# A change to a kernel

A Trainium2 kernel in Tile for eight cores. Each change is traced through the code before it is run; then its result is given, and at the end why.

## The inputs

From the reference program:

~~~python
kernel_name = 'mk_conv_attn_hybrid_d2_conv_nhwc1024_r4_ac42e3'
~~~

The reference program's inputs, by name, type and shape, before any split over the cores:

~~~text
x: bfloat16 [16, 16, 16, 256]
L0_conv_t: bfloat16 [16]
L0_conv_weights1: bfloat16 [16, 16, 16, 2]
L0_conv_ke_weights: bfloat16 [4, 8, 32]
L0_conv_ke_bias: bfloat16 [1, 1, 32]
L1_attn_W_q: bfloat16 [256, 256]
L1_attn_W_k: bfloat16 [256, 256]
L1_attn_W_v: bfloat16 [256, 256]
L1_attn_W_o: bfloat16 [256, 256]
L1_ffn_router_w: bfloat16 [256, 8]
L1_ffn_w_fc: bfloat16 [8, 256, 1024]
L1_ffn_w_proj: bfloat16 [8, 1024, 256]
~~~

## The kernel

This version passes the check below.

~~~python
import math
import ml_dtypes
import numpy as np
import concourse.bass as bass
import concourse.tile as tile
from concourse import mybir
from concourse.replica_groups import (
    PhysicalAddress,
    get_dma_mask_from_physical,
    logical_to_physical_core_id,
)
W = 96
FILL = {}
F32 = mybir.dt.float32
BF16 = mybir.dt.bfloat16
ALU = mybir.AluOpType
AF = mybir.ActivationFunctionType
AX = mybir.AxisListType
NEG = -1.0e30
class _WarmPE:
    def __init__(self, nc):
        self.nc, self.n, self.zero, self.spare = nc, 0, None, None
    def fill(self):
        cols = FILL.get(self.n, 0) if self.spare is not None else 0
        while cols > 0:
            c = min(cols, 128)
            self.nc.tensor.matmul(self.spare[:, 0:c], self.zero[:, 0:128], self.zero[:, 0:c], start=True, stop=True)
            cols -= c
        self.n += 1
    def matmul(self, *args, **kw):
        self.fill()
        return self.nc.tensor.matmul(*args, **kw)
    def transpose(self, *args, **kw):
        self.fill()
        return self.nc.tensor.transpose(*args, **kw)
def input_shard_spec():
    return {"x": (("core_a", "core_b", "hbm"), None, None, None)}
def _consts():
    P = 128
    l = np.arange(256)
    m = np.arange(16)
    ang = 2 * np.pi * np.outer(l, m) / 256.0
    F = np.concatenate([np.cos(ang), -np.sin(ang)], axis=1)
    sc = np.where(m == 0, 1.0, 2.0) / 256.0
    Gr = (np.cos(ang) * sc).T
    Gi = (-np.sin(ang) * sc).T
    Gi[0] = 0.0
    G = np.concatenate([Gr, Gi], axis=0)
    q = np.arange(P)
    cmask = np.concatenate([np.zeros((P, P)), np.where(q[None, :] <= q[:, None], 0.0, NEG)], axis=1)
    tri = (q[:, None] < q[None, :]).astype(np.float64)
    Fp = F.reshape(2, P, 32).transpose(1, 0, 2).reshape(P, 64)
    Gz = np.zeros((P, 4, 256))
    for g in range(4):
        Gz[32 * g:32 * g + 32, g] = G
    GT = np.tile(G.reshape(32, 2, P).transpose(2, 1, 0), (1, 1, 4)).reshape(P, 256)
    gb = (q[:, None] // 32 == np.arange(4)[None, :])
    Gz = Gz.reshape(P, 1024)
    io = np.tile(np.arange(1, W + 1)[None, :], (P, 1))
    ca = np.concatenate([np.eye(P), Fp], axis=1).astype(ml_dtypes.bfloat16)
    cb = np.concatenate([Gz, cmask, tri, np.ones((P, P)), GT, io], axis=1).astype(ml_dtypes.bfloat16)
    gm = (q[:, None] // 8 == q[None, :] // 8) / 8.0
    half = 16
    fr = np.exp(np.float32(-math.log(10000.0)) * np.arange(half, dtype=np.float32) / np.float32(half)).astype(np.float32)
    ct = np.zeros((32, 3))
    ct[:, 0] = np.concatenate([fr, fr])
    ct[:, 1] = np.concatenate([np.zeros(16), np.full(16, 0.25)])
    ct[:, 2] = np.concatenate([np.zeros(16), np.full(16, np.pi / 2)])
    em = np.zeros((P, 16))
    k = np.arange(32)
    em[:32] = (k[:, None] // 8 == np.arange(16)[None, :] % 4)
    tm = ((q[:, None] // 16) % 4 == np.arange(4)[None, :])
    e8 = np.tile(np.arange(8)[None, :], (P, 1))
    cf = np.concatenate([gm, em, tm, e8, gb], axis=1).astype(np.float32)
    return ca, cb, cf, ct.astype(np.float32)
def kernel(tc, ins, outs):
    nc = tc.nc
    P = 128
    can, cbn, cfn, ctn = _consts()
    ca_d = nc.inline_tensor(can, name="cst_a")
    cb_d = nc.inline_tensor(cbn, name="cst_b")
    cf_d = nc.inline_tensor(cfn, name="cst_f")
    ct_d = nc.inline_tensor(ctn, name="cst_t")
    out = outs[0]
    PE = mybir.EngineType.PE
    from contextlib import ExitStack, nullcontext
    with ExitStack() as st:
        cp = st.enter_context(tc.sbuf_pool(name="cp", bufs=1))
        wp = st.enter_context(tc.sbuf_pool(name="wp", bufs=1))
        sp = st.enter_context(tc.sbuf_pool(name="sp", bufs=2))
        s3 = st.enter_context(tc.sbuf_pool(name="s3", bufs=3))
        ps = st.enter_context(tc.psum_pool(name="ps", bufs=2))
        pz = st.enter_context(tc.psum_pool(name="pz", bufs=1))
        pe = _WarmPE(nc)
        def psum(tag, shape, dt, name):
            return (ps if tag in "abh" else pz).tile(shape, dt, name=name, tag=tag)
        x = []
        xv = ins["x"].rearrange("b t i c -> (b t i) c").rearrange("(n p) c -> p n c", p=P)
        def load(eng, shape, dt, src, name, pool=cp):
            t = pool.tile(shape, dt, name=name)
            eng.dma_start(out=t[:], in_=src)
            return t
        xa = load(nc.sync, [P, 2, 2, 256], BF16, xv.rearrange("p (b n) c -> p b n c", b=2), "xa")
        x = [xa[:, 0], xa[:, 1]]
        ca = load(nc.sync, [P, can.shape[1]], BF16, ca_d[:, :], "ca")
        tb = load(nc.sync, [32, 16], BF16, ins["L0_conv_t"][:].partition_broadcast(32), "tb")
        ct = load(nc.sync, [32, 3], F32, ct_d[:, :], "ct")
        w8 = cp.tile([P, 16, 16, 2], BF16, name="w8")
        nc.sync.dma_start(out=w8[:].rearrange("p o x r -> p (o x r)"),
                          in_=ins["L0_conv_weights1"].rearrange("i o x r -> i (o x r)").partition_broadcast(8))
        cf = load(nc.sync, [P, cfn.shape[1]], F32, cf_d[:, :], "cf")
        keb = load(nc.sync, [32, 32], BF16, ins["L0_conv_ke_weights"].rearrange("h c m -> (h c) m"), "keb")
        kbb = load(nc.sync, [P, 32], BF16,
                   ins["L0_conv_ke_bias"].rearrange("a b m -> (a b m)").partition_broadcast(P), "kbb")
        Wqk = {}
        for nm in ("o", "q", "k", "v"):
            Wqk[nm] = load(nc.gpsimd, [P, 2, 256], BF16, ins["L1_attn_W_" + nm].rearrange("(k p) d -> p k d", p=P), "W" + nm)
        Rb = load(nc.sync, [P, 2, 8], BF16, ins["L1_ffn_router_w"].rearrange("(k p) e -> p k e", p=P), "Rb")
        cb = load(nc.sync, [P, cbn.shape[1]], BF16, cb_d[:, :], "cb")
        wfa = wp.tile([P, 8, 2, 1024], BF16, name="wfa")
        wpa = wp.tile([P, 8, 8, 256], BF16, name="wpa")
        for e in range(8):
            nc.sync.dma_start(out=wfa[:, e], in_=ins["L1_ffn_w_fc"][e].rearrange("(k p) f -> p k f", p=P))
            nc.sync.dma_start(out=wpa[:, e], in_=ins["L1_ffn_w_proj"][e].rearrange("(k p) d -> p k d", p=P))
        wfc = [wfa[:, e] for e in range(8)]
        wpj = [wpa[:, e] for e in range(8)]
        ident = ca[:, 0:128]
        Fm = ca[:, 128:192].rearrange("p (k m) -> p k m", k=2)
        Gz = cb[:, 0:1024].rearrange("p (g l) -> p g l", g=4)
        cmask = cb[:, 1024:1280]
        tri = cb[:, 1280:1408]
        ones = cb[:, 1408:1536]
        GT = cb[:, 1536:1792].rearrange("p (k m) -> p k m", k=2)
        iota1 = cb[:, 1792:1792 + W]
        gm = cf[:, 0:128]
        em = cf[0:32, 128:144]
        tm = cf[:, 144:148]
        e8 = cf[:, 148:156]
        gb = cf[:, 156:160]
        freq, ph4, phs = ct[:, 0:1], ct[:, 1:2], ct[:, 2:3]
        wz = cp.tile([P, 256], BF16, name="wz")
        mh = cp.tile([P, 4], F32, name="mh")
        E = cp.tile([32, 16], F32, name="E")
        wt = cp.tile([P, 2, 16, 2], F32, name="wt")
        WBD = cp.tile([P, 32, 4, 16], BF16, name="WBD")
        WBA = cp.tile([P, 16, 4, 16], BF16, name="WBA")
        ab8 = cp.tile([P, 16, 16], BF16, name="ab8")
        awb = cp.tile([P, 2, 16], BF16, name="awb")
        rn = cp.tile([P, 16, 2], F32, name="rn")
        def timestep():
            v = nc.vector
            a_ = cp.tile([32, 16], F32, name="a_")
            u_ = cp.tile([32, 16], F32, name="u_")
            r_ = cp.tile([32, 16], F32, name="r_")
            v.tensor_scalar(a_[:], tb[:], freq, None, ALU.mult)
            yield
            v.tensor_scalar(u_[:], a_[:], 1.0 / (2 * math.pi), ph4, ALU.mult, ALU.add)
            yield
            MAGIC = 12582912.0
            v.tensor_scalar(u_[:], u_[:], MAGIC, None, ALU.add)
            yield
            v.tensor_scalar(u_[:], u_[:], MAGIC, None, ALU.subtract)
            yield
            C1 = 6.28125
            C2 = float(np.float32(np.round((2 * math.pi - C1) * 2**21) / 2**21))
            C3 = 2 * math.pi - C1 - C2
            src = a_
            for c in (C1, C2, C3):
                v.scalar_tensor_tensor(r_[:], u_[:], -c, src[:], ALU.mult, ALU.add)
                src = r_
                yield
            v.tensor_scalar(r_[:], r_[:], phs, 3.1415925, ALU.add, ALU.min)
            yield
            v.tensor_scalar(r_[:], r_[:], -3.1415925, None, ALU.max)
            nc.scalar.activation(E[:], r_[:], AF.Sin)
        kef = cp.tile([32, 32], F32, name="kef")
        def conv_weights():
            Em = cp.tile([32, 16, 16], F32, name="Em")
            nc.vector.tensor_tensor(Em[:], E[:].unsqueeze(2).to_broadcast([32, 16, 16]),
                                    em.unsqueeze(1).to_broadcast([32, 16, 16]), ALU.mult)
            pt = psum("h", [P, 2, 32], F32, "pt")
            for h in range(2):
                pe.matmul(pt[:, h, :], Em[:].rearrange("k t i -> k (t i)")[:, h * 128:(h + 1) * 128], kef[:],
                                 start=True, stop=True)
            return pt
        def conv_weights2(pt):
            nc.vector.tensor_tensor(wt[:].rearrange("p h x r -> p h (x r)"), pt[:],
                                    kbb[:].unsqueeze(1).to_broadcast([P, 2, 32]), ALU.add)
        w8r = w8[:].rearrange("p o x r -> p (x r) o")
        def expand(t):
            if t == 1:
                nc.scalar.activation(WBD[:, :, t, :], w8r, AF.Copy, scale=tm[:, t:t + 1])
            else:
                nc.vector.tensor_scalar(WBD[:, :, t, :], w8r, tm[:, t:t + 1], None, ALU.mult)
        a8 = cp.tile([P, 16, 16], F32, name="a8")
        sq8 = cp.tile([P, 16, 16, 2], F32, name="sq8")
        def abs_weights():
            nc.scalar.activation(sq8[:], w8[:], AF.Square)
        def abs_weights2():
            nc.gpsimd.tensor_tensor(a8[:], sq8[:, :, :, 0], sq8[:, :, :, 1], ALU.add)
        def expand_abs():
            for t in range(4):
                nc.vector.tensor_scalar(WBA[:, :, t, :], ab8[:], tm[:, t:t + 1], None, ALU.mult)
        def conv_norm():
            sq = cp.tile([P, 2, 16, 2], F32, name="sq")
            nc.vector.tensor_tensor(sq[:], wt[:], wt[:], ALU.mult)
            aw = cp.tile([P, 2, 16], F32, name="aw")
            nc.vector.tensor_tensor(aw[:], sq[:, :, :, 0], sq[:, :, :, 1], ALU.add)
            nc.scalar.activation(awb[:], aw[:], AF.Sqrt)
            nc.scalar.preload_act_table(AF.Exp)
        def conv_norm2():
            pn = psum("h", [P, 16, 2], F32, "pn")
            for xx in range(16):
                for g in range(2):
                    r = slice(64 * g, 64 * g + 64)
                    pe.matmul(pn[r, xx, :], WBA[r, xx].rearrange("p t o -> p (t o)"), awb[r, :, xx],
                                     start=True, stop=True)
            nc.vector.tensor_scalar(rn[:], pn[:], 1e-12, 1.0, ALU.add, ALU.max)
            nc.vector.reciprocal(rn[:], rn[:])
        WoT = cp.tile([P, 2, 256], BF16, name="WoT")
        A = cp.tile([P, 2, 256], BF16, name="A")
        B = cp.tile([P, 2, 264], BF16, name="B")
        Rc = cp.tile([P, 2, 8], F32, name="Rc")
        Rhl = cp.tile([P, 2, 16], BF16, name="Rhl")
        GRhl = cp.tile([P, 4, 16], BF16, name="GRhl")
        Rf = cp.tile([P, 2, 8], F32, name="Rf")
        def router_a():
            pR = psum("h", [P, 8], F32, "pR")
            for k in range(2):
                pe.matmul(pR[:], ones, Rb[:, k, :], start=(k == 0), stop=(k == 1))
            return pR
        def router_b(pR):
            for k in range(2):
                nc.vector.scalar_tensor_tensor(Rc[:, k, :], pR[:], -1.0 / 256, Rf[:, k, :], ALU.mult, ALU.add)
            nc.vector.tensor_copy(Rhl[:, :, 0:8], Rc[:])
            nc.vector.tensor_tensor(Rhl[:, :, 8:16], Rc[:], Rhl[:, :, 0:8], ALU.subtract)
        def router_c():
            pGR = psum("h", [P, 8], F32, "pGR")
            i = 0
            for h in range(2):
                for k in range(2):
                    pe.matmul(pGR[:], GT[:, k, :], Rhl[:, k, 8 * h:8 * h + 8], start=(i == 0), stop=(i == 3))
                    i += 1
            pWR = psum("b", [P, 2, 16], F32, "pWR")
            for ek in range(2):
                for dk in range(2):
                    pe.matmul(pWR[:, ek, :], Wqk["o"][:, dk, ek * 128:(ek + 1) * 128], Rhl[:, dk, :],
                                     start=(dk == 0), stop=(dk == 1))
            return pGR, pWR
        WR = cp.tile([P, 2, 8], F32, name="WR")
        GR = cp.tile([P, 4, 8], F32, name="GR")
        wrh = cp.tile([P, 2, 8], F32, name="wrh")
        WRhl = cp.tile([P, 2, 2, 8], BF16, name="WRhl")
        def router_d(pGR, pWR):
            nc.vector.tensor_copy(wrh[:], pWR[:, :, 0:8])
            gbb = gb.unsqueeze(2).to_broadcast([P, 4, 8])
            nc.vector.tensor_tensor(GR[:], pGR[:].unsqueeze(1).to_broadcast([P, 4, 8]), gbb, ALU.mult)
            nc.vector.tensor_tensor(WR[:], pWR[:, :, 8:16], wrh[:], ALU.add)
            nc.vector.tensor_copy(GRhl[:, :, 0:8], GR[:])
            nc.vector.tensor_tensor(GRhl[:, :, 8:16], GR[:], GRhl[:, :, 0:8], ALU.subtract)
            nc.vector.tensor_copy(WRhl[:, 0], WR[:])
            nc.vector.tensor_tensor(WRhl[:, 1], WR[:], WRhl[:, 0], ALU.subtract)
        def router_e():
            pBR = psum("h", [P, 2, 8], F32, "pBR")
            for dk in range(2):
                i = 0
                for h in range(2):
                    for ek in range(2):
                        pe.matmul(pBR[:, dk, :], Wqk["v"][:, ek, dk * 128:(dk + 1) * 128], WRhl[:, h, ek, :],
                                         start=(i == 0), stop=(i == 3))
                        i += 1
            nc.vector.tensor_copy(B[:, :, 256:264], pBR[:])
        def weight_products0():
            pw = psum("h", [P, 2, 256], BF16, "pw")
            for ek in range(2):
                for dk in range(2):
                    pe.transpose(pw[:, dk, ek * 128:(ek + 1) * 128], Wqk["o"][:, ek, dk * 128:(dk + 1) * 128], ident)
            nc.scalar.copy(WoT[:], pw[:])
        def weight_products1():
            pA = psum("h", [P, 2, 256], F32, "pA")
            for dk in range(2):
                for ek in range(2):
                    pe.matmul(pA[:, dk, :], Wqk["q"][:, ek, dk * 128:(dk + 1) * 128], Wqk["k"][:, ek, :],
                                     start=(ek == 0), stop=(ek == 1))
            nc.scalar.activation(A[:], pA[:], AF.Copy, scale=1.0 / 16)
        def weight_products2():
            pB = psum("h", [P, 2, 256], F32, "pB")
            for dk in range(2):
                for ek in range(2):
                    pe.matmul(pB[:, dk, :], Wqk["v"][:, ek, dk * 128:(dk + 1) * 128], WoT[:, ek, :],
                                     start=(ek == 0), stop=(ek == 1))
            nc.scalar.copy(B[:, :, 0:256], pB[:])
        xT = cp.tile([P, 2, 2, 256], BF16, name="xT")
        def conv_px():
            pxs = []
            for b in range(2):
                px = psum("ab"[b], [P, 2, 256], BF16, "px")
                for k in range(2):
                    for n in range(2):
                        pe.transpose(px[:, k, n * 128:(n + 1) * 128], x[b][:, n, k * 128:(k + 1) * 128], ident)
                pxs.append(px)
            return pxs
        def conv_front(pxs, fill):
            gst = cp.tile([P, 2, 2, 2], F32, name="gst")
            bs = cp.tile([P, 2, 2, 6], F32, name="bs")
            for b in range(2):
                for k in range(2):
                    nc.vector.bn_stats(bs[:, b, k, :], pxs[b][:, k, :])
                nc.scalar.copy(xT[:, b], pxs[b][:])
            for b in range(2):
                for k in range(2):
                    nc.vector.bn_aggr(gst[:, b, k, :], bs[:, b, k, :])
                    fill()
            gs4 = gst[:].rearrange("p b k s -> p (b k) s")
            g2 = cp.tile([P, 4], F32, name="g2")
            nc.vector.tensor_tensor(g2[:], gs4[:, :, 0], gs4[:, :, 0], ALU.mult)
            fill()
            nc.vector.tensor_tensor(gs4[:, :, 1], gs4[:, :, 1], g2[:], ALU.add)
            for _ in range(5):
                fill()
            return gs4
        def conv_pg(gs4):
            pg = psum("g", [P, 4, 2], F32, "pg")
            pe.matmul(pg[:].rearrange("p a b -> p (a b)"), gm, gs4.rearrange("p a b -> p (a b)"),
                             start=True, stop=True)
            return pg
        def conv_front2(pg, fill):
            gs = cp.tile([P, 4, 2], F32, name="gs")
            nc.vector.tensor_copy(gs[:], pg[:])
            gv = cp.tile([P, 4], F32, name="gv")
            nc.vector.tensor_tensor(gv[:], gs[:, :, 0], gs[:, :, 0], ALU.mult)
            nc.vector.scalar_tensor_tensor(gv[:], gs[:, :, 1], 1e-5, gv[:], ALU.add, ALU.subtract)
            grs = cp.tile([P, 4], F32, name="grs")
            nc.gpsimd.tensor_tensor(grs[:], gv[:], mh[:], ALU.pow)
            nm = cp.tile([P, 2, 4], BF16, name="nm")
            nc.vector.tensor_scalar(nm[:, 0, :], gs[:, :, 0], -1.0, None, ALU.mult)
            nc.vector.scalar_tensor_tensor(nm[:, 1, :], gs[:, :, 0], -1.0, nm[:, 0, :], ALU.mult, ALU.subtract)
            fill()
            Fs = cp.tile([P, 2, 2, 32], BF16, name="Fs")
            for b in range(2):
                nc.vector.tensor_tensor(Fs[:, b], Fm, grs[:, 2 * b:2 * b + 2].unsqueeze(2).to_broadcast([P, 2, 32]),
                                        ALU.mult)
            return nm, Fs
        def conv_mid(nm, Fs):
            pf = psum("g", [P, 2, 2, 2, 16], F32, "pf")
            for b in range(2):
                first = True
                for j in range(2):
                    for k in range(2):
                        pe.matmul(pf[:, b].rearrange("p n r x -> p n (r x)"),
                                         nm[:, j, 2 * b + k:2 * b + k + 1].to_broadcast([P, P]),
                                         Fs[:, b, k, :].unsqueeze(1).to_broadcast([P, 2, 32]),
                                         start=(first and b == 0), stop=False, skip_group_check=True)
                        first = False
                for n in range(2):
                    for k in range(2):
                        pe.matmul(pf[:, b, n].rearrange("p r x -> p (r x)"), xT[:, b, k, n * 128:(n + 1) * 128],
                                         Fs[:, b, k, :], start=False, stop=(k == 1), skip_group_check=True)
            return pf
        Z = cp.tile([P, 16, 3, 2, 2], BF16, name="Z")
        def conv_mid2(pf):
            t1 = cp.tile([P, 2, 2, 2, 16], F32, name="t1")
            t2 = cp.tile([P, 2, 2, 2, 16], F32, name="t2")
            wre = wt[:, :, :, 0].unsqueeze(2).to_broadcast([P, 2, 2, 16])
            wim = wt[:, :, :, 1].unsqueeze(2).to_broadcast([P, 2, 2, 16])
            for b in range(2):
                nc.vector.tensor_tensor(t1[:, b], pf[:, b], wre, ALU.mult)
                nc.vector.tensor_tensor(t2[:, b], pf[:, b], wim, ALU.mult)
            zv = Z[:].rearrange("p x c b h -> p c b h x")
            nc.vector.tensor_tensor(zv[:, 1], t1[:, :, :, 0, :], t2[:, :, :, 1, :], ALU.subtract)
            nc.vector.tensor_tensor(zv[:, 2], t1[:, :, :, 1, :], t2[:, :, :, 0, :], ALU.add)
            nc.vector.scalar_tensor_tensor(zv[:, 0], t1[:, :, :, 1, :], -1.0, t2[:, :, :, 0, :], ALU.mult, ALU.subtract)
        def conv_mix(po):
            for xx in range(16):
                for ri in range(2):
                    for g in range(2):
                        r = slice(64 * g, 64 * g + 64)
                        pe.matmul(po[r, xx], WBD[r, 2 * xx + ri].rearrange("p t o -> p (t o)"),
                                         Z[r, xx, 1 - ri:3 - ri].rearrange("p c b h -> p (c b h)"),
                                         start=(ri == 0), stop=(ri == 1))
        def conv_back(po):
            OF = cp.tile([P, 2, 2, 2, 16], BF16, name="OF")
            pov = po[:].rearrange("p x (r b h) -> p b h r x", r=2, b=2)
            rnb = rn[:].rearrange("p x h -> p h x").unsqueeze(2).to_broadcast([P, 2, 2, 16])
            for b in range(2):
                nc.vector.tensor_tensor(OF[:, b], pov[:, b], rnb, ALU.mult)
            yield
            pot = psum("g", [P, P], BF16, "pot")
            pe.transpose(pot[:], OF[:].rearrange("p b h r x -> p (b h r x)"), ident)
            OFT = cp.tile([P, P], BF16, name="OFT")
            nc.vector.tensor_copy(OFT[:], pot[:])
            pc = {}
            for b in range(2):
                pc[b] = [psum("ab"[b], [P, 256], F32, "pc") for n in range(2)]
                for n in range(2):
                    pe.matmul(pc[b][n][:], ident, x[b][:, n, :], start=True, stop=False)
            yield
            for b in range(2):
                for n in range(2):
                    pe.matmul(pc[b][n][:], OFT[:], Gz[:, 2 * b + n, :], start=False, stop=True)
            yield pc, OFT
        def token_logits(OFT):
            tl = psum("g", [P, 4, 8], F32, "tlp")
            for g in range(4):
                b, n = divmod(g, 2)
                for k in range(2):
                    for h in range(2):
                        pe.matmul(tl[:, g, :], xT[:, b, k, n * 128:(n + 1) * 128], Rhl[:, k, 8 * h:8 * h + 8],
                                         start=(k == 0 and h == 0), stop=False)
                for h in range(2):
                    pe.matmul(tl[:, g, :], OFT[:], GRhl[:, g, 8 * h:8 * h + 8], start=False, stop=(h == 1))
            t = cp.tile([P, 2, 2, 8], F32, name="tl")
            nc.scalar.copy(t[:].rearrange("p b n e -> p (b n) e"), tl[:])
            return t
        def ln_stats(src, rs_out, nm):
            mv = cp.tile([P, 2, 2], F32, name="mv" + nm)
            bs = sp.tile([P, 2, 6], F32, name="bs2")
            for n in range(2):
                nc.vector.bn_stats(bs[:, n, :], src[n])
            for n in range(2):
                nc.vector.bn_aggr(mv[:, n, :], bs[:, n, :])
            ve = cp.tile([P, 2], F32, name="ve" + nm)
            nc.vector.tensor_scalar(ve[:], mv[:, :, 1], 1e-5, None, ALU.add)
            nc.gpsimd.tensor_tensor(rs_out[:], ve[:], mh[:, 0:2], ALU.pow)
            return mv
        def ln_apply(src, dst, mv, rs, nm):
            nmr = cp.tile([P, 1], F32, name="nmr" + nm)
            nc.vector.scalar_tensor_tensor(nmr[:], mv[:, 1, 0:1], -1.0, rs[:, 1:2], ALU.mult, ALU.mult)
            nc.vector.tensor_scalar(dst[:, 0, :], src[0], mv[:, 0, 0:1], rs[:, 0:1], ALU.subtract, ALU.mult)
            nc.scalar.activation(dst[:, 1, :], src[1], AF.Identity, bias=nmr[:], scale=rs[:, 1:2])
        T2s, lgs, Ms = {}, {}, {}
        def mask(b, pS):
            if b:
                both = psum("g", [P, 384], F32, "pS")
            for qt in (1, 0):
                kv = 128 * (qt + 1)
                pS[qt] = both[:, 256 - 256 * qt:384 - 128 * qt] if b else psum("h", [P, 256], F32, "pS")
                pe.matmul(pS[qt][:, :kv], ident, cmask[:, 256 - kv:256], start=(b == 0 or qt == 1), stop=False,
                          skip_group_check=True)
        def attn_stage(b, pc, tl):
            tg = "ab"[b]
            xn = cp.tile([P, 2, 256], BF16, name=f"xn{b}")
            rs1 = cp.tile([P, 2], F32, name=f"rs1{b}")
            src = [t[:] for t in pc]
            mv = ln_stats(src, rs1, f"1{b}")
            yield
            ln_apply(src, xn, mv, rs1, f"1{b}")
            T1 = cp.tile([P, 2, 256], F32, name=f"T1{b}")
            for n in range(2):
                nc.scalar.copy(T1[:, n, :], pc[n][:])
            xnT = cp.tile([P, 2, 256], BF16, name=f"xnT{b}")
            yield
            pxt = psum("h" if b == 0 else "acc", [P, 2, 256], BF16, "pxt")
            for n in range(2):
                if n:
                    yield
                for k in range(2):
                    pe.transpose(pxt[:, k, n * 128:(n + 1) * 128], xn[:, n, k * 128:(k + 1) * 128], ident)
            nc.vector.tensor_copy(xnT[:], pxt[:])
            pS, V = {}, cp.tile([P, 2, 264], BF16, name=f"V{b}")
            mask(b, pS)
            yield
            uT = cp.tile([P, 2, 256], BF16, name=f"uT{b}")
            pu = [psum(tg, [P, 256], F32, "pu") for _ in range(2)]
            for dk in range(2):
                for k in range(2):
                    pe.matmul(pu[dk][:], A[:, k, dk * 128:(dk + 1) * 128], xnT[:, k, :],
                                     start=(k == 0), stop=(k == 1))
            nc.scalar.copy(uT[:, 0, :], pu[0][:])
            nc.scalar.copy(uT[:, 1, :], pu[1][:])
            yield
            def values(n):
                pv = psum(tg, [P, 264], F32, "pv")
                for k in range(2):
                    pe.matmul(pv[:], xnT[:, k, n * 128:(n + 1) * 128], B[:, k, :],
                                     start=(k == 0), stop=(k == 1))
                nc.scalar.copy(V[:, n, :], pv[:])
            values(0)
            for qt in (1, 0):
                kv = 128 * (qt + 1)
                for k in range(2):
                    pe.matmul(pS[qt][:, :kv], uT[:, k, qt * 128:(qt + 1) * 128],
                                     xnT[:, k, :kv], start=False, stop=(k == 1), skip_group_check=True)
            values(1)
            yield
            T2 = cp.tile([P, 2, 256], F32, name=f"T2{b}")
            lg = cp.tile([P, 2, 8], F32, name=f"lg{b}")
            nmx, pr, sm, rsm, prT, pO = {}, {}, {}, {}, {}, {}
            for qt in (1, 0):
                kv = 128 * (qt + 1)
                nmx[qt] = sp.tile([P, 1], F32, name="nmx")
                nc.vector.tensor_reduce(nmx[qt][:], pS[qt][:, :kv], AX.X, ALU.max, negate=True)
                pr[qt] = sp.tile([P, 256], BF16, name="pr")
                sm[qt] = sp.tile([P, 1], F32, name="sm")
                exps[b] = nc.scalar.activation(pr[qt][:, :kv], pS[qt][:, :kv], AF.Exp, bias=nmx[qt][:],
                                               accum_out=sm[qt][:])
            yield
            for qt in (1, 0):
                kv = 128 * (qt + 1)
                rsm[qt] = sp.tile([P, 1], F32, name="rsm")
                nc.vector.reciprocal(rsm[qt][:], sm[qt][:])
                pT = psum(tg, [P, 256], BF16, "pT")
                for kt in range(qt + 1):
                    pe.transpose(pT[:, kt * 128:(kt + 1) * 128], pr[qt][:, kt * 128:(kt + 1) * 128], ident)
                prT[qt] = sp.tile([P, 256], BF16, name="prT")
                (nc.scalar.copy if qt else nc.vector.tensor_copy)(prT[qt][:, :kv], pT[:, :kv])
            yield
            for qt in (1, 0):
                pO[qt] = psum("h" if b == 0 else "bg"[qt], [P, 264], F32, "pO")
                for kt in range(qt + 1):
                    pe.matmul(pO[qt][:], prT[qt][:, kt * 128:(kt + 1) * 128], V[:, kt, :],
                                     start=(kt == 0), stop=(kt == qt))
                nc.vector.scalar_tensor_tensor(lg[:, qt, :], pO[qt][:, 256:264], rsm[qt][:], tls[0][:, b, qt, :], ALU.mult, ALU.add)
                nc.vector.scalar_tensor_tensor(T2[:, qt, :], pO[qt][:, 0:256], rsm[qt][:], T1[:, qt, :], ALU.mult, ALU.add)
            T2s[b], lgs[b] = T2, lg
            yield
        exps, tls, Cs, wss, Ps = {}, {}, {}, {}, {}
        def route_stage(b):
            tg = "ab"[b]
            T2, lg = T2s[b], lgs[b]
            top = cp.tile([P, 2, 8], F32, name=f"top{b}")
            tix = cp.tile([P, 2, 8], mybir.dt.uint32, name=f"tix{b}")
            for n in (1, 0):
                nc.vector.max(top[:, n, :], lg[:, n, :])
            xn2 = cp.tile([P, 2, 256], BF16, name=f"xn2{b}")
            rs2 = cp.tile([P, 2], F32, name=f"rs2{b}")
            src = [T2[:, 0, :], T2[:, 1, :]]
            mv = ln_stats(src, rs2, f"2{b}")
            for n in (1, 0):
                nc.vector.max_index(tix[:, n, :], top[:, n, :], lg[:, n, :])
            OH = cp.tile([P, 2, 2, 8], F32, name=f"OH{b}")
            nc.vector.tensor_tensor(OH[:], e8.unsqueeze(1).unsqueeze(1).to_broadcast([P, 2, 2, 8]),
                                    tix[:, :, 0:2].unsqueeze(3).to_broadcast([P, 2, 2, 8]), ALU.is_equal)
            M = cp.tile([P, 2, 8], BF16, name=f"M{b}")
            nc.vector.tensor_tensor(M[:], OH[:, :, 0, :], OH[:, :, 1, :], ALU.add)
            pp = psum(tg, [P, 2, 8], F32, "pp")
            pe.matmul(pp[:].rearrange("p a b -> p (a b)"), tri, M[:].rearrange("p a b -> p (a b)"),
                             start=True, stop=False, skip_group_check=True)
            pe.matmul(pp[:, 1, :], ones, M[:, 0, :], start=False, stop=True, skip_group_check=True)
            P1 = cp.tile([P, 2, 8], BF16, name=f"P1{b}")
            nc.vector.scalar_tensor_tensor(P1[:], pp[:], 1.0, M[:], ALU.add, ALU.mult)
            Pm = cp.tile([P, 2, 8, W], BF16, name=f"Pm{b}")
            def onehot(e0, e1):
                for n in range(2):
                    nc.vector.tensor_tensor(Pm[:, n, e0:e1], iota1.unsqueeze(1).to_broadcast([P, e1 - e0, W]),
                                            P1[:, n, e0:e1].unsqueeze(2).to_broadcast([P, e1 - e0, W]), ALU.is_equal)
            onehot(0, 2)
            ln_apply(src, xn2, mv, rs2, f"2{b}")
            Ms[b], Ps[b] = (xn2, Pm), (M, P1)
            yield
            dl = cp.tile([P, 2], F32, name=f"dl{b}")
            nc.vector.tensor_tensor(dl[:], top[:, :, 0], top[:, :, 1], ALU.subtract)
            nc.vector.tensor_tensor(dl[:], dl[:], rs2[:], ALU.mult)
            th = cp.tile([P, 2], F32, name=f"th{b}")
            nc.scalar.activation(th[:], dl[:], AF.Tanh, scale=0.5)
            cw = cp.tile([P, 2, 2], F32, name=f"cw{b}")
            nc.vector.tensor_scalar(cw[:, :, 0], th[:], 0.5, 0.5, ALU.mult, ALU.add)
            nc.vector.tensor_scalar(cw[:, :, 1], th[:], -0.5, 0.5, ALU.mult, ALU.add)
            nc.vector.tensor_tensor(OH[:], OH[:], cw[:].unsqueeze(3).to_broadcast([P, 2, 2, 8]), ALU.mult)
            Cb = cp.tile([P, 2, 8], BF16, name=f"C{b}")
            nc.vector.tensor_tensor(Cb[:], OH[:, :, 0, :], OH[:, :, 1, :], ALU.add)
            for e in range(2, 8, 2):
                onehot(e, e + 2)
            Cs[b] = Cb
        def slot_weights(b):
            xn2, Pm = Ms[b]
            pws = psum("g", [W, 8], F32, "pws")
            for e in range(8):
                for n in range(2):
                    pe.matmul(pws[:, e:e + 1], Pm[:, n, e, :], Cs[b][:, n, e:e + 1], start=(n == 0), stop=(n == 1))
            ws = cp.tile([W, 8], F32, name=f"ws{b}")
            nc.vector.tensor_copy(ws[:], pws[:])
            wss[b] = ws
        xes, PTs, hTs, yTs, accs = {}, {}, {}, {}, {}
        def gather(s):
            b, e = divmod(s, 8)
            xn2, Pm = Ms[b]
            pg = psum("g", [P, 2, 2 * W], F32, "pgt")
            for k in range(2):
                for n in range(2):
                    pe.matmul(pg[:, k, :], xn2[:, n, k * 128:(k + 1) * 128],
                                     Pm[:, n, e:e + 2, :].rearrange("p e w -> p (e w)"), start=(n == 0), stop=(n == 1))
            xe = sp.tile([P, 2, 2 * W], BF16, name="xe")
            nc.vector.tensor_copy(xe[:], pg[:])
            for i in range(2):
                xes[s + i] = xe[:, :, i * W:(i + 1) * W]
        def weights_t(s):
            b, e = divmod(s, 8)
            Pm = Ms[b][1]
            ptr = psum("ab"[s // 8], [W, 2, 2, 128], BF16, "ptr")
            for i in range(2):
                for n in range(2):
                    pe.transpose(ptr[:, i, n, :], Pm[:, n, e + i, :], ident)
            PT = s3.tile([W, 2, 2, 128], BF16, name="PT")
            nc.vector.tensor_copy(PT[:], ptr[:])
            for i in range(2):
                PTs[s + i] = PT[:, i]
        def fc(s, hb):
            e = s % 8
            if hb == 0:
                hTs[s] = sp.tile([P, 8, W], BF16, name="hT")
            ph = psum("h", [P, 4, W], F32, "ph")
            for f4 in range(4):
                f = hb * 4 + f4
                for k in range(2):
                    pe.matmul(ph[:, f4, :], wfc[e][:, k, f * 128:(f + 1) * 128], xes[s][:, k, :],
                                     start=(k == 0), stop=(k == 1))
            with nullcontext():
                nc.scalar.activation(hTs[s][:, hb * 4:hb * 4 + 4, :], ph[:], AF.Gelu)
        def proj(s):
            e = s % 8
            py = psum("a", [P, 2, W], F32, "py")
            for dd in range(2):
                for f in range(8):
                    pe.matmul(py[:, dd, :], wpj[e][:, f, dd * 128:(dd + 1) * 128], hTs[s][:, f, :],
                                     start=(f == 0), stop=(f == 7))
            yT = sp.tile([P, 2, W], BF16, name="yT")
            nc.vector.tensor_copy(yT[:], py[:])
            yTs[s] = yT
        def proj_direct(s):
            e = s % 8
            py = psum("a", [W, 256], F32, "pyd")
            for f in range(8):
                pe.matmul(py[:], hTs[s][:, f, :], wpj[e][:, f, :], start=(f == 0), stop=(f == 7))
            y = s3.tile([W, 256], BF16, name="y")
            nc.vector.tensor_scalar(y[:], py[:], wss[s // 8][:, e:e + 1], None, ALU.mult)
            yTs[s] = y
        def yback(s):
            pyt = psum("ab"[s // 8], [W, 256], BF16, "pyt")
            for dd in range(2):
                pe.transpose(pyt[:, dd * 128:(dd + 1) * 128], yTs[s][:, dd, :], ident)
            y = s3.tile([W, 256], BF16, name="y")
            nc.vector.tensor_scalar(y[:], pyt[:], wss[s // 8][:, s % 8:s % 8 + 1], None, ALU.mult)
            yTs[s] = y
        def scatter(s):
            b, e = divmod(s, 8)
            if e == 0:
                accs[b] = psum("acc", [P, 2, 256], F32, "acc")
            acc = accs[b]
            for n in range(2):
                pe.matmul(acc[:, n, :], PTs[s][:, n, :], yTs[s][:], start=(e == 0 and n == 0), stop=(e == 7),
                                 skip_group_check=True)
        def max_count():
            pk = psum("g", [1, 2, 8], F32, "pk")
            for b in range(2):
                for n in range(2):
                    pe.matmul(pk[:, b, :], ones[:, 0:1], Ps[b][0][:, n, :], start=(n == 0), stop=(n == 1))
            mc = cp.tile([1, 1], mybir.dt.int32, name="mc")
            nc.vector.tensor_reduce(mc[:], pk[:].rearrange("p b e -> p (b e)"), AX.X, ALU.max)
            return mc
        def overflow(mc):
            cnt = nc.values_load(mc[:], min_val=0, max_val=256, skip_runtime_bounds_check_because="a count of 256 tokens")
            Cm = cp.tile([P, 8, 4], F32, name="Cm")
            xT2 = cp.tile([P, 2, 512], BF16, name="xT2")
            hD = cp.tile([P, 8, 512], BF16, name="hD")
            with tc.If(cnt > W):
                for b in range(2):
                    xn2 = Ms[b][0]
                    nc.vector.scalar_tensor_tensor(Cm[:, :, 2 * b:2 * b + 2].rearrange("p e n -> p n e"), Ps[b][1][:], W + 0.5,
                                                   Cs[b][:], ALU.is_gt, ALU.mult)
                    ptx = psum("b", [P, 2, 256], BF16, "ptx")
                    for n in range(2):
                        for k in range(2):
                            pe.transpose(ptx[:, k, n * 128:(n + 1) * 128], xn2[:, n, k * 128:(k + 1) * 128], ident)
                    nc.vector.tensor_copy(xT2[:, :, 256 * b:256 * b + 256], ptx[:])
                with tc.For_i(0, 8) as e:
                    for f in range(8):
                        pd = psum("h", [P, 512], F32, "pd")
                        for k in range(2):
                            pe.matmul(pd[:], wfa[:, bass.ds(e, 1), k, f * 128:(f + 1) * 128].rearrange("p a f -> p (a f)"),
                                             xT2[:, k, :], start=(k == 0), stop=(k == 1))
                        nc.scalar.activation(hD[:, f, :], pd[:], AF.Gelu)
                    for b in range(2):
                        for n in range(2):
                            pye = psum("b", [P, 256], F32, "pye")
                            for f in range(8):
                                pe.matmul(pye[:], hD[:, f, (2 * b + n) * 128:(2 * b + n + 1) * 128],
                                                 wpa[:, bass.ds(e, 1), f, :].rearrange("p a f -> p (a f)"),
                                                 start=(f == 0), stop=(f == 7))
                            nc.vector.scalar_tensor_tensor(
                                T2s[b][:, n, :], pye[:], Cm[:, bass.ds(e, 1), 2 * b + n:2 * b + n + 1].rearrange("p a f -> p (a f)"),
                                T2s[b][:, n, :], ALU.mult, ALU.add)
        evs = [cp.tile([P, 7, 2, 256], BF16, name="every0")]
        evs += [cp.tile([P, 7, 1, 256], BF16, name=f"every1{n}") for n in range(2)]
        def send(b, cc):
            acc, T2 = accs[b], T2s[b]
            parts = [(0, 2)] if b == 0 else [(0, 1), (1, 2)]
            mine = []
            for n0, n1 in parts:
                m = cp.tile([P, n1 - n0, 256], BF16, name=f"mine{b}{n0}")
                for n in range(n0, n1):
                    nc.vector.tensor_tensor(m[:, n - n0, :], acc[:, n, :], T2[:, n, :], ALU.add)
                mine.append(m)
            slots = [0] if b == 0 else [1, 2]
            for arm in tc.SwitchCoreId([mybir.EngineType.Pool], n=128):
                rank = arm.logical % 8
                base = arm.logical - rank
                phys = [logical_to_physical_core_id(base + r, 0, trn_type="TRN2") for r in range(8)]
                dst = PhysicalAddress.from_phys(phys[0])
                masks = [get_dma_mask_from_physical(p, phys[0]) for p in phys]
                if rank == 0 and b == 0:
                    cc.wait_entry_barrier(synchronizes=[t[:] for t in evs])
                for i, m in zip(slots, mine):
                    ev = evs[i]
                    if rank:
                        cc.remote_dma(ev[:, rank - 1], m[:], remote_sem=cc.sems[i], pid=dst.pnc, routing_id=dst.rid,
                                      dma_engine_mask=masks[rank])
                    else:
                        cc.wait_inc(cc.sems[i], sum(m.bit_count() for m in masks[1:]), acquire=[ev[:]])
            of = out.rearrange("b t i c -> (b t i) c").rearrange("(r b n p) c -> b p r n c", r=8, b=2, p=P)
            if b == 0:
                nc.sync.dma_start(out=of[b][:, 0], in_=mine[0][:])
                for r in range(1, 8):
                    nc.sync.dma_start(out=of[b][:, r], in_=evs[0][:, r - 1])
            else:
                for n, eng in ((0, nc.sync), (1, nc.scalar)):
                    eng.dma_start(out=of[b][:, 0, n], in_=mine[n][:, 0])
                for n, eng in ((0, nc.sync), (1, nc.scalar)):
                    eng.dma_start(out=of[b][:, 1:8, n], in_=evs[1 + n][:, :, 0])
        def step(s, more=()):
            if s < 16:
                fc(s, 0)
            if 3 <= s < 19:
                scatter(s - 3)
            if s < 16:
                fc(s, 1)
            for m in more:
                m()
            if s % 2 == 1 and s + 1 < 16:
                gather(s + 1)
            if 2 <= s < 18:
                if s - 2 < 15:
                    yback(s - 2)
            if s % 2 == 0 and s < 16:
                weights_t(s)
            if 1 <= s < 17:
                (proj if s - 1 < 15 else proj_direct)(s - 1)
        V_, S_, G_ = mybir.EngineType.DVE, mybir.EngineType.Activation, mybir.EngineType.Pool
        with tc.manual_schedule(engines={PE, V_, S_, G_}):
            nc.vector.memset(wz[:], 0.0)
            pe.zero = wz
            pe.spare = psum("acc", [P, 128], F32, "warm")
            nc.gpsimd.memset(mh[:], -0.5)
            nc.scalar.preload_act_table(AF.Sin)
            ts = timestep()
            pxs = conv_px()
            gs4 = conv_front(pxs, lambda: next(ts, None))
            for _ in ts:
                pass
            expand(1)
            pg = conv_pg(gs4)
            weight_products0()
            abs_weights()
            weight_products1()
            nc.gpsimd.tensor_copy(kef[:], keb[:])
            nc.gpsimd.tensor_copy(Rf[:], Rb[:])
            nc.scalar.preload_act_table(AF.Sqrt)
            pt = [None]
            def fill():
                expand(0)
                pt[0] = conv_weights()
                expand(2)
            nm, Fs = conv_front2(pg, fill)
            abs_weights2()
            for t in evs:
                nc.gpsimd.memset(t[:].rearrange("p r n c -> p (r n c)"), 0.0)
            expand(3)
            pf = conv_mid(nm, Fs)
            conv_weights2(pt[0])
            pR = router_a()
            conv_mid2(pf)
            nc.scalar.activation(ab8[:].rearrange("p x o -> p o x"), a8[:], AF.Sqrt)
            conv_norm()
            po = psum("a", [P, 16, 8], F32, "po")
            conv_mix(po)
            expand_abs()
            router_b(pR)
            conv_norm2()
            cbk = conv_back(po)
            next(cbk)
            pGR, pWR = router_c()
            next(cbk)
            pc, OFT = next(cbk)
            router_d(pGR, pWR)
            at = [attn_stage(b, pc[b], None) for b in range(2)]
            next(at[0])
            weight_products2()
            router_e()
            next(at[1])
            next(at[0])
            tls[0] = token_logits(OFT)
            while True:
                for b in range(2):
                    if next(at[b], at) is at:
                        at[b] = None
                if at[0] is None and at[1] is None:
                    break
                at = [a or iter(()) for a in at]
        with tc.collective(replica_groups=[list(range(8))], shared_outs=[t[:] for t in evs], sems=3) as cc:
            with tc.manual_schedule(engines={PE}):
                ro0, ro1 = route_stage(0), route_stage(1)
                next(ro0)
                gather(0)
                next(ro0, None)
                for s in range(11):
                    if s == 3:
                        pe.spare = None
                    step(s, {2: [lambda: slot_weights(0), lambda: next(ro1), lambda: next(ro1, None)],
                             7: [lambda: slot_weights(1)]}.get(s, ()))
                    if s == 7:
                        mc = max_count()
            overflow(mc)
            send(0, cc)
            with tc.manual_schedule(engines={PE}):
                for s in range(11, 19):
                    step(s)
            send(1, cc)
~~~

## The check

Each version is built for the chip and then run in the instruction-level simulator with its race detector on. The run must end, and the outputs must be finite and agree with the reference within bounds. A version can fail by a data race, a semaphore race, a deadlock, NaN or inf, wrong values, a read of memory that it has not written, or a refusal by the build. The simulator fills memory that was never written with NaN and refuses most reads of bytes that still belong to an earlier tile. Tile gives a tile its slot at its first write; tiles of one tag take their slots in the order in which the code first writes them, while other ready work may be reordered; a deadlock over slots is found when the kernel is built.

## Change 1, to the kernel above

~~~diff
--- before.py
+++ after.py
@@ -10,7 +10,7 @@
     logical_to_physical_core_id,
 )
 W = 96
-FILL = {}
+FILL = {0: 2464, 8: 2176, 17: 544, 37: 928, 186: 1400, 191: 800, 234: 2600, 236: 1700, 240: 700}
 F32 = mybir.dt.float32
 BF16 = mybir.dt.bfloat16
 ALU = mybir.AluOpType
~~~

### Trace

1. The diff has one hunk. `FILL` goes from empty to nine keys: 0, 8, 17, 37, 186, 191, 234, 236 and 240. It touches `_WarmPE.fill`, the PSUM tile `warm` (tag "acc", [128,128] F32), and the SBUF tile `wz` as both operands. No semaphore, shape or index elsewhere changes.

2. What each key emits. `fill` loops `c = min(cols, 128)`. Key 0: 2464 = 19*128 + 32, so 20 matmuls, the last with c=32. Key 8: 17 matmuls. Key 17: 544 gives 5. Key 234: 2600 gives 21, the last with c=40. Each writes `self.spare[:, 0:c]` with `start=True, stop=True`.

3. Are the operands legal and written? `nc.vector.memset(wz[:], 0.0)` precedes `pe.zero = wz`, and `wz` is [128,256] BF16, so `zero[:, 0:128]` and `zero[:, 0:c]` are in range. The output is 128 partitions by at most 128 fp32, 512 bytes inside one 2 KiB bank. Nothing reads `warm`, and the operands are zero. These points close.

4. Does `start=True` clear another group's bits? The Trainium skill's PSUM page says first_mm clears the whole bank on the written quadrants. Tags a, b, h have 2 buffers each, and g and acc have 1 each: 6 + 2 = 8 banks, all used. A fill therefore harms only whatever sits in the "acc" bank. The question becomes who owns that bank at each fill.

5. Users of tag "acc": `pe.spare = psum("acc", [P, 128], F32, "warm")`; `pxt = psum("h" if b == 0 else "acc", ...)` for b=1; `accs[b] = psum("acc", ...)` in `scatter`. The pool is `pz`, `bufs=1`. Before the change `warm` was never written, so it took no slot. Now it is first written at n=0 and holds the only one.

6. Counting calls of `fill`, first part. `conv_px` has 8 calls: 0..7. `conv_pg`: 8. `weight_products0`: 9..12. `weight_products1`: 13..16. `conv_weights`: 17, 18. `conv_mid`: 2*(4+4)=16, 19..34. `router_a`: 35, 36. `conv_mix`: 64, 37..100. `conv_norm2`: 32, 101..132. `router_c`: 8, 133..140. `conv_back`: 1+4+4, 141..149. `weight_products2`: 150..153. `router_e`: 154..161. `token_logits`: 24, 162..185. Keys 0, 8, 17 and 37 fall before any other "acc" tile, so they are harmless.

7. The attention loop. Before it, `at[0]` has been advanced twice and `at[1]` once. Round 1: `at[0]` makes two transposes, 186 and 187; `at[1]` runs `ln_apply` with no PE call. Round 2: `at[0]` makes transposes 188, 189 and masks 190, 191; then `at[1]` first writes its `pxt` in "acc" at n=192. Keys 186 and 191 come before this, so up to here `warm` could be finished.

8. Is `pe.spare` dropped before n=192? The only clearing line is `if s == 3: pe.spare = None`, in the expert loop. So the test `self.spare is not None` still holds afterwards.

9. From 192 on. Rounds 2 and 3: `pxt` b=1 192, 193; `pu` b=0 194..197; `pxt` 198, 199; masks 200, 201. Then `at[0]` values and scores 202..209; `pu` b=1 210..213; values and scores b=1 214..221; `pT` b=0 222..224; `pO` b=0 225..227; `pT` b=1 228..230; `pO` b=1 231..233. Next is `route_stage(0)`: the `tri` matmul is n=234. `gather(0)` takes 236..239, and `fc(0, 0)` starts at 240. Keys 234, 236 and 240 all fire with `spare` set to the old `warm`.

10. Who waits for whom? The release of `warm` depends on all its accessors, including the matmuls emitted at 234, 236 and 240. The first transpose into `pxt` b=1, n=192, needs that single slot and so needs the release. Both are on PE, whose order inside `tc.manual_schedule(engines={PE, V_, S_, G_})` and the later `engines={PE}` block is code order. With the data chain through `M`, transpose 192 waits on the matmuls of 236 and 240, which stand behind the `tri` matmul and so behind it. The data chain gives the same cycle: the matmul of n=234 takes `M`, which comes from the logits of the preceding attention; and tiles of one tag are first written in code order, so `pxt` cannot come ahead of `warm`.

11. Could the late fills instead overwrite `pxt` or `acc` silently? That would need the slot handed over while `warm` still has accessors, which the release rule excludes. `scatter` at s=3 lies beyond the cycle and is never reached.

12. Weighing. Operands, bank size and the early fills hold. The fault is the `warm` tile living past the first write of `pxt` b=1 in a one-slot tag. It holds on every schedule and should show up as a slot deadlock when the kernel is built. The forecast is D.

Verdict before the run: it deadlocks (chance of passing: 6 in 100).

### Result

The version deadlocked.

~~~text
concourse.bass_interp.DeadlockException: Deadlock detected!
Tile pxt_615 (needed by I-616, InstMatmult from kernel.py::35) is waiting for a slot of tag 'acc' of pool 'pz' (bufs=1); all of that tag's slots are held by warm_189.
If the tiles on a line above must be live at the same time, raise bufs= for their tag or give some of them another tag.
Core 0, ins I-617, InstMatmult from kernel.py::35 deadlocked waiting for instruction I-616, InstMatmult from kernel.py::35 to start in instruction I-617
Core 0, ins I-621, InstMatmult from kernel.py::32 deadlocked waiting for instruction I-617, InstMatmult from kernel.py::35 to start in instruction I-621
Core 0, ins I-622, InstMatmult from kernel.py::32 deadlocked waiting for instruction I-621, InstMatmult from kernel.py::32 to start in instruction I-622
Core 0, ins I-623, InstMatmult from kernel.py::32 deadlocked waiting for instruction I-621, InstMatmult from kernel.py::32 to start in instruction I-623
Core 0, ins I-625, InstTensorCopy from kernel.py::469 deadlocked waiting for instruction I-622, InstMatmult from kernel.py::32 to complete in instruction I-625
Core 0, ins I-626, InstTensorCopy from kernel.py::470 deadlocked waiting for instruction I-624, InstMatmult from kernel.py::32 to complete in instruction I-626
Core 0, ins I-626, InstTensorCopy from kernel.py::470 deadlocked waiting for instruction I-625, InstTensorCopy from kernels/tile_own
~~~

## Trying a fix

Steps 9 and 10 found it: `pxt_615` waits for the one slot of tag 'acc', held by `warm_189`, which the fills of keys 234, 236 and 240 still write. Those fills need a tile of their own, first written after `pxt`; the route block supplies the place.

~~~diff
--- before.py
+++ after.py
@@ -799,4 +799,5 @@
         with tc.collective(replica_groups=[list(range(8))], shared_outs=[t[:] for t in evs], sems=3) as cc:
             with tc.manual_schedule(engines={PE}):
+                pe.spare = psum("acc", [P, 128], F32, "warm")
                 ro0, ro1 = route_stage(0), route_stage(1)
                 next(ro0)
~~~

The first `warm` now ends with the fill at 191, before `pxt` at 192. No key lies in 192 to 233, so the new tile is first written at 234, after `xnT` has been copied, and last at 240, before `scatter(0)` writes `acc` at s=3. All nine keys stay and the bank total stays 8. The risk is a miscounted call or a second fault that the deadlock hid; both look small. Chance of passing: 93 in 100.

The patched version passed the check.

The run confirms that a second `warm`, first written at 234, ends the slot cycle with all nine keys kept; the patched version was not run on a chip. The patch cures the fault and gives up no fill. "Those fills need a tile of their own" is too strong: giving the b=1 `pxt` another tag whose slot is free by then, such as "g", would also break the cycle by the code. The run does not show the call numbers themselves.

## Why change 1 failed

The deciding rules are slot assignment at first write, release after all accessors, and the PE order that `manual_schedule` fixes; the first two come from Tile's slot handling. With `FILL = {}` no fill ran, so the declared tile was never written and took no slot; that protected the passing kernel. That later fills are what keeps the slot held follows from the code, not from the message.

On a chip. The build stops while the instructions are being ordered, so no program exists and nothing reaches a chip.

The trace in hindsight. Steps 8 to 10 decided it, and the recount agrees with their call numbers.

Step 10 is too wide in one clause: "The data chain gives the same cycle: the matmul of n=234 takes `M`". The fill at 234 is emitted before the `tri` matmul and reads only `wz`; it has no data dependence on the attention. The fills at 236 and 240 stand behind the `tri` matmul in the PE order, so PE order and the data through `M` together close the cycle.

The result settles that the slot is not handed over early, the doubt of step 11. The patched version keeps the late fills and passes, so their place in the code was not the fault; their sharing one tile with the early fills was.

To carry over. When a change makes a tile written that before was only declared, find its last access as well as its first write, and check that no other tile that needs the same slot is first written between them in an order that the engine order and the data fix.
